# A change to a kernel

A Trainium2 kernel in raw Bass. Each change is traced through the code before it is run; then its result is given, and at the end why.

## The inputs

From the reference program:

~~~python
kernel_name = 'mk_early_fusion_d1_tok_img768_r4_4321bd'
~~~

The reference program's inputs, by name, type and shape:

~~~text
x: float32 [4, 3, 64, 64]
txt: float32 [4, 128, 192]
L0_tok_conv_w: float32 [192, 3, 4, 4]
L0_tok_conv_b: float32 [192]
L0_tok_k_w: float32 [96, 192]
L0_tok_k_b: float32 [96]
L0_tok_v_w: float32 [96, 192]
L0_tok_v_b: float32 [96]
L0_tok_q_w: float32 [96, 192]
L0_tok_q_b: float32 [96]
L0_tok_proj_w: float32 [192, 96]
L0_tok_proj_b: float32 [192]
L0_attn_Wqkv: float32 [192, 576]
L0_attn_bqkv: float32 [576]
L0_attn_Wb1: float32 [192, 128]
L0_attn_Wb2: float32 [128, 60]
L0_attn_temperature: float32 [1]
L0_attn_Wproj: float32 [192, 192]
L0_attn_bproj: float32 [192]
L0_attn_ln_w: float32 [192]
L0_attn_ln_b: float32 [192]
L0_attn_mn_w: float32 [16]
L0_attn_mn_b: float32 [16]
L0_ffn_router_w: float32 [8, 192]
L0_ffn_w1: float32 [8, 512, 192]
L0_ffn_w2: float32 [8, 192, 512]
~~~

## The kernel

This version passes the check below. Parts that the changes do not touch are left out, as marked.

~~~python
from contextlib import ExitStack
from math import log, prod
import concourse.bass as bass
from concourse import mybir
ALU = mybir.AluOpType
ACT = mybir.ActivationFunctionType
F32 = mybir.dt.float32
F16 = mybir.dt.float16
BF16 = mybir.dt.bfloat16
I32 = mybir.dt.int32
U32 = mybir.dt.uint32
AX_X = mybir.AxisListType.X
P = 128
B = 4
NI = 256
D = 192
DC = D // 2
KD = 96
NP1 = 3 * 4 * 4 + 1
CT = 3
T = B * CT
IT = NI // P
H = 12
DH = D // H
# ... lines 25 to 28 left out
VS = 64.0
# ... lines 30 to 33 left out
E = 8
# ... lines 35 to 39 left out
STEP = 8
LAG = 2
assert (NS - LEAD) % STEP == 0
WIN = STEP + LAG
# ... lines 44 to 46 left out
WS = 256.0
# ... lines 48 to 54 left out
EPS = 1e-5
# ... lines 56 to 61 left out
def build(nc, A, x2_dram, y_dram, out):
    with ExitStack() as ctx:
        def sb(name, shape, dt=F32):
            return ctx.enter_context(nc.sbuf_tensor(name, shape, dt))
        def sem(name):
            return ctx.enter_context(nc.semaphore(name))
        bank = [ctx.enter_context(nc.psum_tensor(f"bank{i}", [P, 512], F32)) for i in range(8)]
# ... lines 69 to 83 left out
        wtok, btok, pjt = parts_of("first_place", (DC, 2, 3 * KD), (1, 3 * KD), (KD, D))
# ... lines 85 to 89 left out
        (x2,) = parts_of("second_place", (P, 2, CT * D))
        x2 = x2.rearrange("p b (c d) -> p b c d", d=D)
        xn, eb, th, g1, g1T, xs = parts_of("third_place", (P, 2, D), (P, 2, 2 * D), (P, 2, R), (P, 2, R), (P, 2, P), (P, 2 * D))
        xs = xs.bitcast(F16).rearrange("p (b n) -> p b n", b=2)
        osq, keep, ls, ex, pb, tmp, selsum, tot, inc, sel2 = parts_of(
            "third_place", (P, 2, H * DH), (P, E, T), (P, T, E), (P, T, E), (P, T, E), (P, T, E), (P, T, E), (P, E, T), (P, E, T), (P, 2 * T * E))
        osq = osq.rearrange("p v (h e) -> p v h e", e=DH)
# ... lines 97 to 103 left out
        before = sb("before", [P, P])
# ... lines 105 to 112 left out
        cwb = sb("cwb", [DC, 2, NP1])
# ... lines 114 to 126 left out
        hr = sb("hr", [P, T, D + E])
        h, raw = hr[:, :, 0:D], hr[:, :, D:D + E]
# ... lines 129 to 132 left out
        wp = sb("wp", [DC + 1, 2, D + E])
        mnw = sb("mnw", [DC, 1])
        mnb = sb("mnb", [DC, 1])
        bp = sb("bp", [DC + 1, D])
        temp = sb("temp", [P, 1])
        htemp = sb("htemp", [P, 1])
        stat = sb("stat", [P, T, 6])
        mv = sb("mv", [P, T, 2])
        nwt = sb("nwt", [P, 6, CT * H])
# ... lines 142 to 151 left out
        wpT = [v[:].rearrange("p t h -> p (t h)")[0:DC, 0:2 * (DC + 1)].rearrange("p (k n) -> p k n", k=2) for v in (ga, gb)]
# ... lines 153 to 159 left out
        oT = sb("oT", [DC + 1, CT, 2, P])
        xr = sb("xr", [P, 2 * CT, 2 * D], F16)
        wr = sb("wr", [DC, 2, E])
        std = sb("std", [P, T])
        r2 = sb("r2", [P, T])
# ... lines 165 to 190 left out
        pow8 = sb("pow8", [1, WIN])
        packf = sb("packf", [1, len(WINDOWS), WIN])
# ... lines 193 to 226 left out
        s_step = sem("step")
# ... lines 228 to 272 left out
        s_t0_free = sem("t0_free")
        s_t1_full = sem("t1_full")
        s_t1_free = sem("t1_free")
        s_at_mm = sem("at_mm")
        s_athigh_ready = sem("athigh_ready")
        s_atlow_ready = sem("atlow_ready")
# ... lines 279 to 285 left out
        s_var_ready = sem("var_ready")
        s_ohat_ready = sem("ohat_ready")
        s_rstd_ready = sem("rstd_ready")
        s_x2_ready = sem("x2_ready")
# ... lines 290 to 295 stand in the diff
        s_w_loaded = [sem(f"w_loaded{i}") for i in range(2 * T // CT)]
        s_w_high = sem("w_high")
        s_w_low = sem("w_low")
        s_iota_ready = sem("iota_ready")
# ... lines 300 to 325 left out
        s_y_loaded = [[sem(f"y{k}_loaded{b}") for b in range(B)] for k in range(2)]
        s_gate_ready = sem("gate_ready")
        s_first_scaled = sem("first_scaled")
        s_first_added = sem("first_added")
# ... lines 330 to 349 stand in the diff
            ne = STG // width
            es = slice(0, ne) if half is None else slice(half * ne // 2, (half + 1) * ne // 2)
            wx_ = by_expert[:, e0 + es.start:e0 + es.stop, :]
            return (staging[n][:, 0:ne * width].rearrange("p (e c) -> p e c", c=width)[:, es, :],
                    wx_[:, :, high:high + width], wx_[:, :, low:low + width])
# ... lines 355 to 365 left out
        def _(sp):
# ... lines 367 to 369 left out
            def weights(n):
                kind, e0 = jobs[n]
                width = parts[kind][0]
                cols = STG // width * width
                w = A[kind][:, e0 * width:e0 * width + cols]
# ... lines 375 to 382 left out
            for dst, src_ in ((wq[:, :, 0:3 * D + R], A["wq"]), (lnw[:], A["lnw"]), (lnb[:], A["lnb"]), (bq, A["bqkv"]),
                             (wb2[:], A["wb2"]), (wp[0:DC, :, 0:D], A["wp"]), (mnw[:], A["mnw"]), (mnb[:], A["mnb"]),
                             (bp[DC:DC + 1, :], A["bproj"]), (temp[:], A["temp"]), (wr[:], A["wr"])):
# ... lines 386 to 393 left out
            for n in range(FIRST, len(jobs)):
# ... lines 395 to 397 left out
            for b in range(B):
                sp.wait_ge(s_xhi_ready, 2 * (b + 1))
                sp.wait_ge(s_xlo_ready, 2 * (b + 1))
# ... lines 401 to 413 left out
        def _(pool):
            step = [0]
            def link(ins):
                step[0] += 1
                ins.then_inc(s_pool_step, 1)
                pool.wait_ge(s_pool_step, step[0])
# ... lines 420 to 439 left out
            for dst, pattern, base, mul in ((iota_e, [[1, E]], -E, 0), (iota_p, [[1, P]], 0, 0), (iota_p16, [[1, P]], 0, 0),
                                            (row1, [[0, 1]], 1, 1), (choice1, [[1, 2 * T]], 1, 0)):
                pool.iota(dst[:], pattern, base=base, channel_multiplier=mul, allow_small_or_imprecise_dtypes=True).then_inc(s_iota_ready, 1)
# ... lines 443 to 459 left out
            def gated_values(b):
                w = slice(b * CT * H, (b + 1) * CT * H)
                g_ = gate1[:].rearrange("p t h -> p (t h)")[:, w]
                pool.tensor_tensor(v32[:, w, :], v32[:, w, :], g_.unsqueeze(2).broadcast_to([P, CT * H, DH]), ALU.mult).then_inc(s_gated, 1)
            def values_low(b):
                w = slice(b * CT * H, (b + 1) * CT * H)
                pool.wait_ge(s_vhigh_ready, b + 1)
                pool.tensor_tensor(vg[:, w, 1, 0:DH], v32[:, w, :], vg[:, w, 0, 0:DH], ALU.subtract).then_inc(s_vg_ready, 1)
            def rows_low(b):
                pool.wait_ge(s_xhi_ready, 2 * (b + 1))
                xrow, xf = xr[:, b % 2 * CT:(b % 2 + 1) * CT, :], x2[:, b % 2, :, :]
                pool.tensor_tensor(xrow[:, :, P:2 * P], xf[:, :, 0:P], xrow[:, :, 0:P], ALU.subtract).then_inc(s_xlo_ready, 1)
                pool.tensor_tensor(xrow[:, :, P + D:2 * D], xf[:, :, P:D], xrow[:, :, 2 * P:P + D], ALU.subtract).then_inc(s_xlo_ready, 1)
# ... lines 473 to 475 left out
            def normed_heads(b):
                pool.wait_ge(s_rstd_ready, b + 1)
                pool.tensor_tensor(o[:, b % 2], o[:, b % 2], nwt[:, 1, :].unsqueeze(2).broadcast_to([P, CT * H, DH]), ALU.mult).then_inc(s_ohat_ready, 1)
# ... lines 479 to 481 left out
            for t in range(1, T):
# ... lines 483 to 492 left out
                if t - 2 in rows_at:
                    pool.wait_ge(s_at_mm, 2 * t + 1)
                    rows_low(rows_at[t - 2])
# ... lines 496 to 524 left out
        def _(pe):
            pe.wait_ge(s_tok_loaded, 96)
            for i in range(3):
                w = slice(i * KD, (i + 1) * KD)
# ... lines 529 to 593 left out
            for j in range(2):
                pe.matmul(bank[7][:, D:D + E], ones[0:DC, :], wr[:, j, :], start=(j == 0), stop=(j == 1))
            for lo, hi, bk in ((0, 512, 4), (512, 3 * D, 7)):
                for c in range(2):
                    rows = P if c == 0 else D - P
                    mm = pe.matmul(bank[bk][0:1, 0:hi - lo], lnb[0:rows, c:c + 1], wq[0:rows, c, lo:hi], start=(c == 0), stop=(c == 1))
            mm.then_inc(s_lnb_mm, 1)
            for c in range(2):
                mm = pe.matmul(bank[7][DC:DC + 1, 0:D], mnb[:, 0:1], wp[0:DC, c, 0:D], start=(c == 0), stop=(c == 1))
# ... lines 603 to 612 left out
            for j in range(2):
                rows = DC + j
                for k in range(2):
                    c0 = (2 * j + k) * (DC + 1)
                    mm = pe.transpose(bank[7][0:DC, c0:c0 + rows], wp[0:rows, j, k * DC:(k + 1) * DC], ident[0:rows, 0:rows])
# ... lines 618 to 620 left out
            for j in range(2):
                rows = DC + j
                for k in range(2):
                    mm = pe.matmul(bank[7][0:rows, 400 + j * E:400 + (j + 1) * E], wpT[j][:, k, 0:rows], wr[:, k, :], start=(k == 0), stop=(k == 1))
# ... lines 625 to 635 left out
            def projected(out_, t, c0, c1):
                x_, w = xT[:, t % 2], w_half[:, :, :, c0:c1]
# ... lines 638 to 670 left out
            def heads_t(t):
# ... lines 672 to 675 left out
                for half, u, full, free in ((0, use0["tr", t], s_t0_full, s_t0_free), (1, use1["tr", t], s_t1_full, s_t1_free)):
# ... lines 677 to 695 left out
            def masked_scores(t, half):
                if t:
                    pe.wait_ge(s_atlow_ready, 4 * (t - 1) + 2 * half + 2)
# ... lines 699 to 705 left out
                if half == 0:
                    pe.wait_ge(s_t0_free, use0["tr", t] + 1)
                    pe.wait_ge(s_t1_free, use1["tr", t] + 1)
                for g in range(half * GB, (half + 1) * GB):
                    for i in range(HG):
                        r = slice(SLOT * i, SLOT * (i + 1))
# ... lines 712 to 728 left out
            def state_numerators(t):
# ... lines 730 to 734 left out
                if c:
                    pe.wait_ge(s_state_ready, 2 * b + c)
                    for g in range(G):
                        w = slice(g * HG * VE, (g + 1) * HG * VE)
# ... lines 739 to 742 left out
            def numerators(t, half):
                c = t % CT
                for n in (2 * half, 2 * half + 1):
                    i, g0 = n % 2, n // 2 * GB
                    pe.wait_ge(s_atlow_ready, 4 * t + n + 1)
# ... lines 748 to 753 left out
            def outputs_t(t):
                b, c = divmod(t, CT)
                pe.wait_ge(s_t0_free, use0["o", t])
                pe.wait_ge(s_ohat_ready, b + 1)
                for j in range(2):
                    mm = pe.transpose(bank[0][0:DC, j * P:(j + 1) * P],
                                      o[:, b % 2, c * H:(c + 1) * H, :].rearrange("p h e -> p (h e)")[:, j * DC:(j + 1) * DC], ident[:])
                mm.then_inc(s_t0_full, 1)
            def project(t):
                pe.wait_ge(s_t0_free, use0["o", t] + 1)
                pe.wait_ge(s_t1_free, use1["o", t])
                if t == 0:
                    pe.wait_ge(s_wpr_ready, 2)
                for j in range(2):
                    mm = pe.matmul(bank[1][:, 0:D + E], oT[0:DC + j, t % 2, j, :], wp[0:DC + j, j, :], start=(j == 0), stop=(j == 1))
                mm.then_inc(s_t1_full, 1)
# ... lines 770 to 774 left out
            for t in range(T + 1):
# ... lines 776 to 780 left out
                    heads_t(t + 2)
                if t < T:
                    numerators(t, 1)
                if t + 1 < T:
# ... lines 785 to 797 stand in the diff
                    c0 = i % 2 * 2 * P + j * P
# ... lines 799 to 820 stand in the diff
            pe.matmul(bank[0][:, 0:T * E], before[:], mv_, start=True, stop=True)
            pe.matmul(bank[0][:, T * E:2 * T * E], ones[:], mv_, start=True, stop=True).then_inc(s_rank_mm, 1)
            pe.wait_ge(s_onehot_ready, 2)
            for n in range(2 * T):
# ... lines 825 to 836 left out
            def weights(n, count=WIN):
                word = pe.value_load(expert[0:1, bass.ds(n, 1)], min_val=0, max_val=8 ** WIN - 1)
# ... lines 839 to 861 left out
            def down(i, k, w, first=False):
# ... lines 863 to 868 left out
                for m in range(MC):
                    c = slice(m * P, (m + 1) * P)
# ... lines 871 to 875 left out
            pe.wait_ge(s_w_low, len(jobs))
# ... lines 877 to 902 left out
        def _(act):
            def weights_high(n):
                w, high, _low = staged(n)
                act.wait_ge(s_w_loaded[n], 16 * (2 if jobs[n][0] == "w1b" else 1))
                act.activation(high, w, ACT.Copy, scale=WS).then_inc(s_w_high, 1)
            for dst, src_ in ((wq[0:DC, 0, 3 * D + R:], A["wr"][:, 0, :]), (wq[DC:P, 0, 3 * D + R:], A["wr"][0:P - DC, 1, :]),
                              (wq[0:D - P, 1, 3 * D + R:], A["wr"][P - DC:DC, 1, :]), (wq[D - P:P, 1, 3 * D + R:], A["wr"][P - DC:DC, 1, :])):
# ... lines 910 to 922 left out
            def softmax(b):
# ... lines 924 to 926 left out
                for n in range(IT):
                    i = b * IT + n
                    act.activation(prob[:, b % 2, n, :], bank[b % 2][:, n * NI:(n + 1) * NI], ACT.Exp, bias=nbias[:, i:i + 1],
                                   scale=KD ** -0.5, accum_out=rsum[:, i:i + 1]).then_inc(s_prob_ready, 1)
            def himg(b):
                act.wait_ge(s_himg_mm, b + 1)
                act.wait_ge(s_rinv_ready, b + 1)
                for n in range(IT):
                    i = b * IT + n
                    act.activation(h[:, b * CT + n, :], bank[5 + b % 2][:, n * D:(n + 1) * D], ACT.Copy, scale=rinv[:, i:i + 1]).then_inc(s_himg_ready, 1)
# ... lines 937 to 949 left out
            for j in range(2):
                act.activation(wpT[j][:, :, 0:DC + j], bank[7][0:DC, 2 * j * (DC + 1):2 * (j + 1) * (DC + 1)].rearrange("p (k n) -> p k n", k=2)[:, :, 0:DC + j],
                               ACT.Copy).then_inc(s_wpT_ready, 1)
            act.wait_ge(s_wpr_mm, 1)
            for j in range(2):
                act.activation(wp[0:DC + j, j, D:D + E], bank[7][0:DC + j, 400 + j * E:400 + (j + 1) * E], ACT.Copy).then_inc(s_wpr_ready, 1)
# ... lines 956 to 963 left out
            for t in range(T + 2):
                if t < T:
# ... lines 966 to 969 left out
                    act.activation(eb[:, t % 2, :], bank[2 + t % 2][:, 0:2 * D], ACT.Exp, bias=ln_fs[:, 0:1], scale=1.0 / FS).then_inc(s_exp_ready, 1)
# ... lines 971 to 975 left out
                    act.activation(th[:, t % 2, :], bank[4 + t % 2][:, D:D + R], ACT.Tanh, scale=sh[:, t:t + 1]).then_inc(s_tanh_ready, 1)
                    act.activation(v32[:, t * H:(t + 1) * H, :], bank[4 + t % 2][:, 0:D].rearrange("p (h e) -> p h e", e=DH), ACT.Copy,
                                   scale=1.0 / VS).then_inc(s_v_ready, 1)
# ... lines 979 to 983 left out
                if t >= 2:
                    act.wait_ge(s_pr_mm, t - 1)
                    act.activation(pr[:, t - 2, :], bank[7][:, 0:4 * H], ACT.Copy, scale=sh[:, t - 2:t - 1]).then_inc(s_pr_ready, 1)
# ... lines 987 to 992 left out
            def heads_t(t):
# ... lines 994 to 997 left out
                act.wait_ge(s_t0_full, use0["tr", t] + 1)
                act.activation(qT[:, t % 2, :], bank[0][:, 0:G * P // 2].bitcast(F16), ACT.Copy).then_inc(s_t0_free, 1)
                act.wait_ge(s_t1_full, use1["tr", t] + 1)
                act.activation(kT[:, t % 2, :], bank[1][:, 0:G * P // 2].bitcast(F16), ACT.Copy).then_inc(s_t1_free, 1)
            act.wait_ge(s_pr_ready, T)
            act.activation(ga[:], pr[:, :, 0:2 * H], ACT.Tanh, scale=0.5).then_inc(s_ga_ready, 1)
            act.activation(gb[:], pr[:, :, 2 * H:4 * H], ACT.Tanh).then_inc(s_ga_ready, 1)
            act.wait_ge(s_dph_ready, 1)
            act.activation(gd[:], gc[:], ACT.Sin, scale=PI / 4).then_inc(s_sin_ready, 1)
# ... lines 1007 to 1012 left out
            act.activation(gd[:], gc[:], ACT.Tanh, scale=0.25).then_inc(s_gate_tanh, 1)
            act.wait_ge(s_gate_tanh, 1)
            act.activation(gate1[:], gd[:], ACT.Tanh, scale=htemp[:, 0:1]).then_inc(s_gate_tanh, 1)
            for n in range(1, 4):
                scores_high(0, n)
            def values_high(b):
# ... lines 1019 to 1024 stand in the diff
                xrow, xf = xr[:, b % 2 * CT:(b % 2 + 1) * CT, :], x2[:, b % 2, :, :]
                act.activation(xrow[:, :, 0:P], xf[:, :, 0:P], ACT.Copy).then_inc(s_xhi_ready, 1)
                act.activation(xrow[:, :, 2 * P:P + D], xf[:, :, P:D], ACT.Copy).then_inc(s_xhi_ready, 1)
            def head_outputs(t):
                b, c = divmod(t, CT)
                act.wait_ge(s_num_mm, 4 * (t + 1))
                if t >= 2:
                    act.wait_ge(s_var_ready, t - 1)
                act.activation(osq[:, t % 2], num[:, :, 0:DH], ACT.Square)
                act.activation(o[:, b % 2, c * H:(c + 1) * H, :], num[:, :, 0:DH], ACT.Copy)
                act.activation(den_sq[:, b % 2, c * H:(c + 1) * H], num[:, :, DH], ACT.Square, bias=den_eps[:, 0:1], scale=EPS ** 0.5).then_inc(s_o_ready, 1)
            def state_high(t):
                act.wait_ge(s_state32, st_count(t) + 1)
                act.activation(st_half[:, t % 2, 0, :], state[:], ACT.Copy).then_inc(s_sthigh_ready, 1)
            values_high(0)
            heads_t(1)
            state_high(0)
            for t in range(T + 1):
                if t + 1 < T:
                    scores_high(t + 1, 0)
                    scores_high(t + 1, 1)
                if t + 2 < T:
                    heads_t(t + 2)
                if t < T:
                    head_outputs(t)
# ... lines 1050 to 1071 stand in the diff
            def silu(i, k, first=False):
                act.wait_ge(s_up_mm, i + 1)
                if not first:
                    act.wait_ge(s_low_ready, i - 1)
                    act.wait_ge(s_actT_mm, i - 1)
                act.activation(act32[:, k, :], bank[2 + k][:, :], ACT.Silu, scale=1.0 / WS).then_inc(s_act_ready, 1)
                act.activation(acth[:, k, :], bank[2 + k][:, :], ACT.Silu, scale=1.0 / WS).then_inc(s_high_ready, 1)
# ... lines 1079 to 1093 left out
            for b in SUM_SHARED:
                act.wait_ge(s_y_loaded[0][b], 16)
                for t in range(b * CT, (b + 1) * CT):
                    act.activation(yt[0][:, t, :], yt[0][:, t, :], ACT.Copy, scale=gate[:, 0, t:t + 1]).then_inc(s_first_scaled, 1)
        @block.vector
        def _(dve):
            step = [0]
            def link(ins):
                step[0] += 1
                ins.then_inc(s_step, 1)
                dve.wait_ge(s_step, step[0])
            def after(ins):
# ... lines 1106 to 1113 stand in the diff
                dve.wait_ge(s_step, n)
                n = after(dve.tensor_scalar(yi, yi, -1.0, RSQRT_MAGIC, ALU.mult, ALU.add))
                for i in range(3):
                    yield
                    dve.wait_ge(s_step, n)
                    n = after(dve.tensor_tensor(sq, y, y, ALU.mult))
                    yield
                    dve.wait_ge(s_step, n)
                    n = after(dve.scalar_tensor_tensor(out=sq, in0=sq, scalar=-0.5, in1=a, op0=ALU.mult, op1=ALU.mult))
                    yield
                    dve.wait_ge(s_step, n)
                    if i == 2 and ready is not None:
                        dve.scalar_tensor_tensor(out=y, in0=sq, scalar=1.5, in1=y, op0=ALU.add, op1=ALU.mult).then_inc(ready, 1)
                        return
                    n = after(dve.scalar_tensor_tensor(out=y, in0=sq, scalar=1.5, in1=y, op0=ALU.add, op1=ALU.mult))
                yield
                dve.wait_ge(s_step, n)
# ... lines 1131 to 1133 left out
            dve.memset(oT[DC:DC + 1, :, :, :], 1.0).then_inc(s_ones_ready, 1)
            link(dve.memset(vg[:, :, 0, DH:VE], 1.0))
            link(dve.memset(vg[:, :, 1, DH:VE], 0.0))
            link(dve.memset(den_eps[:], EPS ** 0.5 * 1e-6 * FS ** 2))
# ... lines 1138 to 1141 left out
            def weights_low(n, halves=(0, 1)):
                dve.wait_ge(s_w_high, n + 1)
                for half in halves:
                    w, high, low = staged(n, half)
                    ins = dve.scalar_tensor_tensor(out=low, in0=w, scalar=WS, in1=high, op0=ALU.mult, op1=ALU.subtract)
                if half == 1:
                    ins.then_inc(s_w_low, 1)
            def negmax(b):
                dve.wait_ge(s_score_mm, b + 1)
                i = b * IT
                link(dve.tensor_reduce(nmax[:, i:i + IT], bank[b % 2][:, :].rearrange("p (n m) -> p n m", n=IT), AX_X, ALU.max, negate=True))
                dve.tensor_scalar(nbias[:, i:i + IT], nmax[:, i:i + IT], KD ** -0.5, None, ALU.mult).then_inc(s_nbias_ready, 1)
            weights_low(0)
            negmax(0)
            negmax(1)
            def centred(values, mean, ready):
                heads = values.rearrange("p (h e) -> p h e", e=DH)
                link(dve.tensor_reduce(mean, heads, AX_X, ALU.add))
                dve.scalar_tensor_tensor(out=heads, in0=mean.unsqueeze(2).broadcast_to([values.shape[0], H, DH]), scalar=-1.0 / DH,
                                         in1=heads, op0=ALU.mult, op1=ALU.add).then_inc(ready, 1)
            def biases():
# ... lines 1163 to 1165 left out
                dve.tensor_tensor(wp[DC:DC + 1, 1, 0:D], bank[7][DC:DC + 1, 0:D], bp[DC:DC + 1, :], ALU.add).then_inc(s_wp_ready, 1)
                n = after(dve.tensor_tensor(bq[:, 0:512], bank[4][0:1, 0:512], bq[:, 0:512], ALU.add))
                n = after(dve.tensor_tensor(bq[:, 512:3 * D], bank[7][0:1, 0:3 * D - 512], bq[:, 512:3 * D], ALU.add))
                dve.wait_ge(s_step, n)
                for w, scale in ((slice(0, 2 * D), FS), (slice(2 * D, 3 * D), VS)):
                    n = after(dve.tensor_scalar(bq[:, w], bq[:, w], scale, None, ALU.mult))
                n = after(dve.tensor_scalar(htemp[:], temp[:], 0.1, 2.0, ALU.max, ALU.min))
                dve.wait_ge(s_step, n)
# ... lines 1174 to 1177 left out
                n = after(dve.scalar_tensor_tensor(out=wrows, in0=sums, scalar=-1.0 / D, in1=wrows, op0=ALU.mult, op1=ALU.add))
                dve.scalar_tensor_tensor(out=wr[:], in0=sums[0:DC], scalar=-1.0 / D, in1=wr[:], op0=ALU.mult, op1=ALU.add).then_inc(s_wr_ready, 1)
                dve.wait_ge(s_step, n)
                dve.tensor_scalar(wrows, wrows, RS, None, ALU.mult).then_inc(s_wq_ready, 1)
                n = after(dve.tensor_scalar(htemp[:], htemp[:], 0.5, None, ALU.mult))
            def weight_scales():
                for c in range(2):
                    n = after(dve.tensor_scalar(wq[:, c, 2 * D:3 * D], wq[:, c, 2 * D:3 * D], lnw[:, c:c + 1], VS, ALU.mult, ALU.mult))
                    dve.tensor_scalar(wq[:, c, 0:2 * D], wq[:, c, 0:2 * D], lnw[:, c:c + 1], FS, ALU.mult, ALU.mult).then_inc(s_wq_ready, 1)
                    dve.tensor_scalar(wp[0:DC, c, 0:D], wp[0:DC, c, 0:D], mnw[:, 0:1], None, ALU.mult).then_inc(s_wp_ready, 1)
                    dve.wait_ge(s_step, n)
                    centred(wq[:, c, 2 * D:3 * D], vmean[:, c, :], s_wq_ready)
            def moments(t, src):
                link(dve.bn_stats(stat[:, t, :], src))
                link(dve.bn_aggr(mv[:, t, :], stat[:, t, :]))
            def two_norms(t0, t1):
                n = t1 - t0
                a, r = nwt[:, 0, 0:2 * n], nwt[:, 1, 0:2 * n]
                link(dve.tensor_scalar(a[:, 0:n], mv[:, t0:t1, 1], EPS, None, ALU.add))
                link(dve.scalar_tensor_tensor(out=a[:, n:2 * n], in0=a[:, 0:n], scalar=EPS, in1=mv[:, t0:t1, 1], op0=ALU.mult, op1=ALU.add))
                for _ in rsqrt_steps(r, a, 2 * n):
                    pass
                dve.tensor_copy(r12[:, t0:t1], r[:, n:2 * n])
                dve.tensor_tensor(std[:, t0:t1], a[:, n:2 * n], r[:, n:2 * n], ALU.mult)
                dve.scalar_tensor_tensor(out=nmr[:, t0:t1], in0=mv[:, t0:t1, 0], scalar=-1.0, in1=r[:, n:2 * n], op0=ALU.mult, op1=ALU.mult)
                link(dve.tensor_tensor(a[:, 0:n], r[:, 0:n], a[:, n:2 * n], ALU.mult))
                link(dve.scalar_tensor_tensor(out=sh[:, t0:t1], in0=a[:, 0:n], scalar=0.5, in1=r[:, n:2 * n], op0=ALU.mult, op1=ALU.mult))
# ... lines 1205 to 1218 left out
            weights_low(1)
            weights_low(2, (0,))
            prob_t(0)
            prob_t(1)
            weights_low(2, (1,))
            weights_low(3)
# ... lines 1225 to 1274 left out
            for i, full, free in ((0, s_t0_full, s_t0_free), (1, s_t1_full, s_t1_free)):
                dve.wait_ge(full, 1)
                dve.tensor_copy(qkT[:, i, :].bitcast(F16)[:, 0:G * P], bank[i][:, 0:G * P // 2].bitcast(F16)).then_inc(free, 1)
            def scores_low(t, n):
                i, g0 = n % 2, n // 2 * GB
                dve.wait_ge(s_athigh_ready, 4 * t + n + 1)
                dve.scalar_tensor_tensor(out=at_half[:, 1, i, g0:g0 + GB, :], in0=bank[2 + n][:, 0:GB * P].rearrange("p (g l) -> p g l", g=GB), scalar=0.0,
                                         in1=at_half[:, 0, i, g0:g0 + GB, :], op0=ALU.max, op1=ALU.subtract).then_inc(s_atlow_ready, 1)
# ... lines 1283 to 1290 left out
            link(dve.tensor_scalar(gc[:], gc[:], 2.0, -1.0, ALU.mult, ALU.add))
            dve.tensor_tensor(gc[:], gc[:], ga[:, :, 0:H], ALU.mult).then_inc(s_cos_ready, 1)
            scores_low(0, 0)
            dve.wait_ge(s_gate_tanh, 2)
            link(dve.tensor_scalar(gate1[:], gate1[:], 0.5, 1.5, ALU.mult, ALU.add))
# ... lines 1296 to 1324 stand in the diff
                dve.wait_ge(s_step, n)
                if b < B - 1:
                    if b:
                        dve.wait_ge(s_ohat_ready, b)
                    for _ in rsqrt_steps(r, va, CT * H, s_rstd_ready):
                        yield
                    return
                yield from rsqrt_steps(r, va, (c1 - c0) * H)
                if c0 == 0:
                    dve.wait_ge(s_ohat_ready, b)
                dve.tensor_tensor(ob, ob, r.unsqueeze(2).broadcast_to([P, (c1 - c0) * H, DH]), ALU.mult).then_inc(s_ohat_ready, 1)
            def tile_sum(tt):
                u = use1["o", tt]
                dve.wait_ge(s_t1_full, u + 1)
                dve.tensor_tensor(hr[:, tt, :], bank[1][:, 0:D + E], hr[:, tt, :], ALU.add).then_inc(s_t1_free, 1)
                yield
                dve.wait_ge(s_t1_free, u + 1)
                n = after(dve.bn_stats(stat[:, tt, :], h[:, tt, :]))
                yield
                dve.wait_ge(s_step, n)
                n = after(dve.bn_aggr(mv[:, tt, :], stat[:, tt, :]))
                yield
                dve.wait_ge(s_step, n)
            def go_on(chain):
                next(chain, None)
            def finish(chain):
                for _ in chain:
                    pass
# ... lines 1353 to 1356 left out
                    dve.wait_ge(s_state_ready, n)
                dve.tensor_tensor(state[:], bank[7][:, 0:H * VE],
                                  headmask[:].rearrange("p g h e -> p (g h e)"), ALU.mult).then_inc(s_state32, 1)
            for n in range(1, 4):
                scores_low(0, n)
# ... lines 1362 to 1373 stand in the diff
                        scores_low(t + 1, n)
# ... lines 1375 to 1421 stand in the diff
                yield
                dve.wait_ge(s_step, n)
                n = after(dve.tensor_reduce(mx, eq, AX_X, ALU.min))
                yield
                dve.wait_ge(s_step, n)
                n = after(dve.tensor_tensor(dst, be(iota_e[:]), bt(mx), ALU.is_equal))
                yield
                dve.wait_ge(s_step, n)
            def selection():
                n = after(dve.tensor_reduce(mx, raw, AX_X, ALU.max))
                yield
                dve.wait_ge(s_step, n)
                n = after(dve.tensor_tensor(ls, raw, bt(mx), ALU.subtract))
                yield
                dve.wait_ge(s_step, n)
                n = after(dve.tensor_scalar(tmp, ls, 0.0, None, ALU.is_equal))
                yield
                dve.wait_ge(s_step, n)
                yield from first_of(tmp, sel[:, 0, :, :])
                n = after(dve.scalar_tensor_tensor(out=pb, in0=sel[:, 0, :, :], scalar=-1e30, in1=ls, op0=ALU.mult, op1=ALU.add))
                yield
                dve.wait_ge(s_step, n)
                n = after(dve.tensor_reduce(mx, pb, AX_X, ALU.max))
                yield
                dve.wait_ge(s_step, n)
                n = after(dve.tensor_tensor(tmp, pb, bt(mx), ALU.is_equal))
                yield
                dve.wait_ge(s_step, n)
                yield from first_of(tmp, sel[:, 1, :, :])
                dve.tensor_tensor(selsum, sel[:, 0, :, :], sel[:, 1, :, :], ALU.add).then_inc(s_sel_ready, 1)
            def last_rows():
                n = after(dve.bn_stats(stat[:, T - 1, :], h[:, T - 1, :]))
                yield
                dve.wait_ge(s_step, n)
                for t in range(PT, T):
# ... lines 1457 to 1463 stand in the diff
            dve.tensor_tensor(ex, ls, bt(r2[:]), ALU.mult).then_inc(s_ls_ready, 1)
            dve.wait_ge(s_rank_mm, 1)
            link(dve.tensor_copy(tot, bank[0][:, T * E:2 * T * E].rearrange("p (t e) -> p e t", e=E)))
            flat = lambda v: v.rearrange("p e t -> p (e t)")
            link(dve.tensor_tensor_scan(flat(inc), flat(keep), flat(tot), 0.0, ALU.mult, ALU.add))
            n_tiles = after(dve.tensor_scalar(cnti[:], inc[:, :, T - 1], float(P - 1), None, ALU.add))
            n_before = after(dve.tensor_tensor(tot, inc, tot, ALU.subtract))
            dve.wait_ge(s_step, n_tiles)
            n_tiles = after(dve.tensor_scalar(cnti[:], cnti[:], 7, None, ALU.logical_shift_right))
            dve.wait_ge(s_step, n_before)
            n_before = after(dve.tensor_tensor(tmp, bank[0][:, 0:T * E].rearrange("p (t e) -> p t e", e=E), tot.rearrange("p e t -> p t e"), ALU.add))
            dve.wait_ge(s_step, n_tiles)
# ... lines 1476 to 1478 left out
            link(dve.scalar_tensor_tensor(out=tmp, in0=be(cnt[:, 2, :]), scalar=float(P), in1=tmp, op0=ALU.mult, op1=ALU.add))
            both = [P, 2, T, E]
            link(dve.tensor_tensor(sel2, sel[:], tmp.unsqueeze(1).broadcast_to(both), ALU.mult))
            link(dve.tensor_reduce(slot[:], sel2, AX_X, ALU.add))
# ... lines 1483 to 1495 left out
            link(dve.tensor_reduce(expf[:], passed, AX_X, ALU.add))
            dve.wait_ge(s_src_mm, 1)
            link(dve.tensor_copy(src[:, 0:2, :].rearrange("p v j -> p (v j)"), bank[2][:, 0:2 * NSP]))
            link(dve.scalar_tensor_tensor(out=src[:, 2, :], in0=src[:, 1, :], scalar=float(P), in1=src[:, 0, :], op0=ALU.mult, op1=ALU.add))
            link(dve.tensor_scalar(src[:, 3, :], src[:, 0, :], 0.0, NO_TOKEN, ALU.is_equal, ALU.mult))
            link(dve.tensor_tensor(src[:, 2, :], src[:, 2, :], src[:, 3, :], ALU.add))
            dve.tensor_scalar(dst_row[:], src[:, 2, :], -float(P + 1), None, ALU.add).then_inc(s_rows_ready, 1)
            link(dve.tensor_scalar(src[:, 3, :], src[:, 2, :], float(NTOK + P + 1), -float(NTOK), ALU.is_ge, ALU.mult))
            link(dve.tensor_tensor(src[:, 3, :], src[:, 3, :], src[:, 2, :], ALU.add))
            dve.tensor_scalar(tok_row[:], src[:, 3, :], -float(P + 1), None, ALU.add).then_inc(s_rows_ready, 1)
            link(dve.tensor_scalar(expf[:], expf[:], float(E - 1), None, ALU.min))
            for n, i in enumerate(WINDOWS):
                ins = dve.tensor_tensor(packf[:, n, :], expf[:, i:i + WIN], pow8[:], ALU.mult)
            link(ins)
            link(dve.tensor_reduce(packs[:], packf[:].rearrange("p n (a k) -> p n a k", a=2), AX_X, ALU.add))
            link(dve.tensor_copy(packi[:], packs[:]))
            link(dve.tensor_scalar(packi[:, :, 1], packi[:, :, 1], 3 * WIN // 2, None, ALU.logical_shift_left))
            dve.tensor_tensor(expert[:], packi[:, :, 0], packi[:, :, 1], ALU.bitwise_or).then_inc(s_expert_ready, 1)
            dve.wait_ge(s_ex_ready, 1)
# ... lines 1515 to 1520 stand in the diff
                    dve.wait_ge(s_up_mm, i - 1)
                dve.tensor_copy(xe[:, k, :], bank[k][:, 0:3 * P // 2].bitcast(F16)).then_inc(s_xe_ready, 1)
            def low(i, k, first=False):
                dve.wait_ge(s_high_ready, i + 1)
# ... lines 1525 to 1532 left out
            def result(i, k, rnd=None):
                dve.wait_ge(s_down_mm, i + 1)
                if rnd is not None:
# ... lines 1536 to 1540 left out
            dve.tensor_reduce(imp[:], bank[5][:, 0:T * E].rearrange("p (t e) -> p e t", e=E), AX_X, ALU.add).then_inc(s_imp_ready, 1)
# ... lines 1542 to 1562 left out
            for k, ek, bk in ((0, e1, b1), (1, e2, b2)):
                link(dve.tensor_tensor(ls, sel[:, k, :, :], ex, ALU.mult))
                link(dve.tensor_reduce(ek, ls, AX_X, ALU.add))
                link(dve.tensor_tensor(ls, sel[:, k, :, :], be(imp[:]), ALU.mult))
                link(dve.tensor_reduce(bk, ls, AX_X, ALU.add))
            link(dve.tensor_tensor(e1, e1, b2, ALU.mult))
            link(dve.tensor_tensor(e2, e2, b1, ALU.mult))
# ... lines 1570 to 1574 left out
            for b in SUM_ORDER:
                ts = range(b * CT, (b + 1) * CT)
                if b in SUM_SHARED:
                    dve.wait_ge(s_first_added, SUM_SHARED.index(b) + 1)
                else:
                    dve.wait_ge(s_y_loaded[0][b], 16)
                    for t in ts:
                        n = after(dve.scalar_tensor_tensor(out=h[:, t, :], in0=yt[0][:, t, :], scalar=gate[:, 0, t:t + 1], in1=h[:, t, :],
                                                           op0=ALU.mult, op1=ALU.add))
                    dve.wait_ge(s_step, n)
                dve.wait_ge(s_y_loaded[1][b], 16)
                for t in ts:
                    dve.scalar_tensor_tensor(out=h[:, t, :], in0=yt[1][:, t, :], scalar=gate[:, 1, t:t + 1], in1=h[:, t, :],
                                             op0=ALU.mult, op1=ALU.add).then_inc(s_sum_ready, 1)
def kernel(**inputs):
    import numpy as np
    import concourse.bacc as _bacc
    from concourse.bass_utils import run_bass_kernel_spmd as _run
    a = {k: np.asarray(v) for k, v in inputs.items()}
    f32 = np.float32
    two = lambda w: np.ascontiguousarray(w.reshape(2, DC, -1).transpose(1, 0, 2))
# ... lines 1596 to 1600 left out
    lay = {
# ... lines 1602 to 1614 left out
        "wp": two(a["L0_attn_Wproj"]),
        "mnw": np.tile(a["L0_attn_mn_w"], DC // DH)[:, None],
        "mnb": np.tile(a["L0_attn_mn_b"], DC // DH)[:, None],
# ... lines 1618 to 1633 left out
~~~

## The check

Each version is built for the chip and then run in the instruction-level simulator with its race detector on. The run must end, and the outputs must be finite and agree with the reference within bounds. A version can fail by a data race, a semaphore race, a deadlock, NaN or inf, wrong values, a read of memory that it has not written, or a refusal by the build. The simulator fills memory that was never written with NaN and refuses most reads of bytes that still belong to an earlier tile.

## Change 1, to the kernel above

~~~diff
--- before.py
+++ after.py
@@ -290,6 +290,8 @@
         s_last_oT_mm = sem("last_oT_mm")
         s_last_oT = sem("last_oT")
         s_last_proj = sem("last_proj")
+        s_pair_proj = sem("pair_proj")
+        s_r2_ready = sem("r2_ready")
         s_xhi_ready = sem("xhi_ready")
         s_xlo_ready = sem("xlo_ready")
         s_x2_stored = [sem(f"x2_stored{i}") for i in range(2)]
@@ -330,20 +332,20 @@
         s_sum_ready = sem("sum_ready")
         s_out_done = sem("out_done")
         PT = T - CT
-        rows_at = {CT * b + 8: b for b in range(B - 2)}
+        rows_at = {8: 0}
         st_count = lambda t: t // CT * 2 + t % CT
-        def turns(lag):
+        def turns(lag, n):
             order = [("tr", 0), ("tr", 1)]
             for t in range(T + 2):
-                order += [("tr", t + 2)] * (t + 2 < T) + [("o", t - lag)] * (0 <= t - lag < PT)
+                order += [("tr", t + 2)] * (t + 2 < T) + [("o", t - lag)] * (0 <= t - lag < n)
             return {k: n for n, k in enumerate(order)}
-        use0, use1 = turns(4), turns(5)
+        use0, use1 = turns(4, PT), turns(5, PT - 2)
         parts = {"w1a": (FI, P, W1H, W1L), "w1b": (FI, P, W1BH, W1BL), "w2": (MC * D, P, W2H, W2L)}
         jobs = [(k, e0) for k in parts for e0 in range(0, E, STG // parts[k][0])]
         FIRST = 4
         staging = [late[:, n * STG:(n + 1) * STG] if n < FIRST else early[:, n % 2 * STG:(n % 2 + 1) * STG] for n in range(len(jobs))]
         high_at = {0: 4, 3: 5, 5: 6, 8: 7}
-        low_at = {2: 4, 5: 5, 7: 6, 10: 7}
+        low_at = {2: 4, 5: 5, 7: 6}
         def staged(n, half=None):
             kind, e0 = jobs[n]
             width, _rows, high, low = parts[kind]
@@ -785,13 +787,12 @@
                     masked_scores(t + 1, 1)
                 if 0 <= t - 4 < PT:
                     outputs_t(t - 4)
-                if 0 <= t - 5 < PT:
+                if 0 <= t - 5 < PT - 2:
                     project(t - 5)
                 if t + 1 < T:
                     if (t + 1) % CT < 2:
                         state_step(t + 1)
                     state_numerators(t + 1)
-            project(PT - 1)
             def last_outputs_t(i):
                 mm = None
                 for j in range(2):
@@ -799,22 +800,28 @@
                     mm = pe.transpose(bank[2 + i // 2][0:DC, c0:c0 + P],
                                       o[:, (B - 1) % 2, i * H:(i + 1) * H, :].rearrange("p h e -> p (h e)")[:, j * DC:(j + 1) * DC], ident[:])
                 return mm
-            def last_project(i):
+            def project_to(place, rows):
                 mm = None
                 for j in range(2):
-                    mm = pe.matmul(bank[4 + i // 2][:, i % 2 * (D + E):(i % 2 + 1) * (D + E)], oT[0:DC + j, i, j, :], wp[0:DC + j, j, :], start=(j == 0), stop=(j == 1))
+                    mm = pe.matmul(place, rows[0:DC + j, j, :], wp[0:DC + j, j, :], start=(j == 0), stop=(j == 1))
                 return mm
+            def column(bk, n):
+                return bank[bk][:, n * (D + E):(n + 1) * (D + E)]
+            pe.wait_ge(s_atlow_ready, 4 * T)
+            pe.wait_ge(s_t0_free, use0["o", PT - 1] + 1)
+            project_to(column(5, 0), oT[:, (PT - 2) % 2])
+            project_to(column(5, 1), oT[:, (PT - 1) % 2]).then_inc(s_pair_proj, 1)
             pe.wait_ge(s_ohat_ready, B)
-            pe.wait_ge(s_atlow_ready, 4 * T)
             last_outputs_t(0)
             last_outputs_t(1).then_inc(s_last_oT_mm, 1)
             pe.wait_ge(s_last_oT, 1)
-            last_project(0)
-            last_project(1).then_inc(s_last_proj, 1)
+            project_to(column(4, 0), oT[:, 0])
+            project_to(column(4, 1), oT[:, 1]).then_inc(s_last_proj, 1)
             pe.wait_ge(s_ohat_ready, B + 1)
             last_outputs_t(2).then_inc(s_last_oT_mm, 1)
             pe.wait_ge(s_last_oT, 2)
-            last_project(2).then_inc(s_last_proj, 1)
+            pe.wait_ge(s_t1_free, len(use1))
+            project_to(column(1, 0), oT[:, 2]).then_inc(s_last_proj, 1)
             pe.wait_ge(s_sel_ready, 1)
             pe.wait_ge(s_ones_ready, 1)
             mv_ = selsum.rearrange("p t e -> p (t e)")
@@ -1019,6 +1026,11 @@
                 act.wait_ge(s_gated, b + 1)
                 act.activation(vg[:, b * CT * H:(b + 1) * CT * H, 0, 0:DH], v32[:, b * CT * H:(b + 1) * CT * H, :], ACT.Copy).then_inc(s_vhigh_ready, 1)
             def rows_high(b):
+                act.wait_ge(s_r2_ready, (1, 2, 2, 3)[b])
+                if b >= 2:
+                    act.wait_ge(s_xlo_ready, 2 * (b - 1))
+                for t in range(b * CT, (b + 1) * CT):
+                    act.activation(x2[:, b % 2, t % CT, :], h[:, t, :], ACT.Identity, bias=nwt[:, 4, t:t + 1], scale=r2[:, t:t + 1]).then_inc(s_x2_ready, 1)
                 act.wait_ge(s_x2_ready, (b + 1) * CT)
                 if b >= 2:
                     act.wait_ge(s_x2_stored[b % 2], 16)
@@ -1050,22 +1062,22 @@
                 if t + 1 < T:
                     scores_high(t + 1, 2)
                     scores_high(t + 1, 3)
-                    if (t + 1) % CT < 2:
-                        state_high(t + 1)
                 if 0 <= t - 4 < PT:
                     act.wait_ge(s_t0_full, use0["o", t - 4] + 1)
                     act.activation(oT[0:DC, (t - 4) % 2, :, :].rearrange("p c n -> p (c n)"), bank[0][0:DC, 0:2 * P], ACT.Copy).then_inc(s_t0_free, 1)
+                if t + 1 < T and (t + 1) % CT < 2:
+                    state_high(t + 1)
                 if t in high_at:
                     weights_high(high_at[t])
                 if t % CT == 1 and t // CT + 1 < B:
                     values_high(t // CT + 1)
                 if t - 1 in rows_at:
                     rows_high(rows_at[t - 1])
-            act.wait_ge(s_t1_full, len(use1))
+            act.wait_ge(s_pair_proj, 1)
             for i, w in ((0, 4 * P), (1, 2 * P)):
                 act.wait_ge(s_last_oT_mm, i + 1)
                 act.activation(oT[0:DC, 2 * i:2 * i + w // (2 * P), :, :].rearrange("p b c n -> p (b c n)"), bank[2 + i][0:DC, 0:w], ACT.Copy).then_inc(s_last_oT, 1)
-            for b in range(B - 2, B):
+            for b in range(1, B):
                 rows_high(b)
             act.wait_ge(s_ls_ready, 1)
             act.activation(ex, ex, ACT.Exp).then_inc(s_ex_ready, 1)
@@ -1106,8 +1118,8 @@
                 step[0] += 1
                 ins.then_inc(s_step, 1)
                 return step[0]
-            def rsqrt_steps(y, a, w, ready=None):
-                sq = nwt[:, 5, 0:w]
+            def rsqrt_steps(y, a, w, ready=None, sq=None):
+                sq = nwt[:, 5, 0:w] if sq is None else sq
                 yi = y.bitcast(I32)
                 n = after(dve.tensor_scalar(yi, a.bitcast(I32), 1, None, ALU.logical_shift_right))
                 yield
@@ -1296,29 +1308,23 @@
             first = slice(0, CT * H)
             dve.tensor_tensor(v32[:, first, :], v32[:, first, :], gate1[:].rearrange("p t h -> p (t h)")[:, first].unsqueeze(2).broadcast_to([P, CT * H, DH]),
                               ALU.mult).then_inc(s_gated, 1)
-            def second_norm(b):
-                t0 = b * CT
-                va, r, nm = nwt[:, 2, 0:CT], r2[:, t0:t0 + CT], nwt[:, 4, 0:CT]
-                n = after(dve.tensor_scalar(va, mv[:, t0:t0 + CT, 1], EPS, None, ALU.add))
-                yield
-                dve.wait_ge(s_step, n)
-                yield from rsqrt_steps(r, va, CT)
-                n = after(dve.scalar_tensor_tensor(out=nm, in0=mv[:, t0:t0 + CT, 0], scalar=-1.0, in1=r, op0=ALU.mult, op1=ALU.mult))
-                yield
-                dve.wait_ge(s_step, n)
-                if b >= 2:
-                    dve.wait_ge(s_xlo_ready, 2 * (b - 1))
-                for cc in range(CT):
-                    dve.tensor_scalar(x2[:, b % 2, cc, :], h[:, t0 + cc, :], r[:, cc:cc + 1], nm[:, cc:cc + 1],
-                                      ALU.mult, ALU.add).then_inc(s_x2_ready, 1)
+            def second_norm(b0, b1):
+                ts = slice(b0 * CT, b1 * CT)
+                n_ = (b1 - b0) * CT
+                va, r, nm = nwt[:, 2, 0:n_], r2[:, ts], nwt[:, 4, ts]
+                n = after(dve.tensor_scalar(va, mv[:, ts, 1], EPS, None, ALU.add))
+                yield
+                dve.wait_ge(s_step, n)
+                yield from rsqrt_steps(r, va, n_, sq=nwt[:, 2, T:T + n_])
+                dve.scalar_tensor_tensor(out=nm, in0=mv[:, ts, 0], scalar=-1.0, in1=r, op0=ALU.mult, op1=ALU.mult).then_inc(s_r2_ready, 1)
             def head_var(t):
                 b, c = divmod(t, CT)
                 dve.wait_ge(s_o_ready, t + 1)
-                dve.tensor_reduce(nwt[:, 0, c * H:(c + 1) * H], osq[:, t % 2], AX_X, ALU.add).then_inc(s_var_ready, 1)
+                dve.tensor_reduce(nwt[:, 3 * (b % 2), c * H:(c + 1) * H], osq[:, t % 2], AX_X, ALU.add).then_inc(s_var_ready, 1)
             def head_norm(b, c0=0, c1=CT):
                 w = slice(c0 * H, c1 * H)
                 ob = o[:, b % 2, w, :]
-                va, r = nwt[:, 0, w], nwt[:, 1, w]
+                va, r = nwt[:, 3 * (b % 2), w], nwt[:, 1, w]
                 dve.wait_ge(s_var_ready, b * CT + c1)
                 n = after(dve.scalar_tensor_tensor(out=va, in0=va, scalar=1.0 / DH, in1=den_sq[:, b % 2, w], op0=ALU.mult, op1=ALU.add))
                 yield
@@ -1362,12 +1368,29 @@
             dve.wait_ge(s_vhigh_ready, 1)
             dve.tensor_tensor(vg[:, first, 1, 0:DH], v32[:, first, :], vg[:, first, 0, 0:DH], ALU.subtract).then_inc(s_vg_ready, 1)
             state_product(0)
+            def together(one, other):
+                for _ in one:
+                    go_on(other)
+            def pair_sum():
+                ts = slice(PT - 2, PT)
+                dve.wait_ge(s_pair_proj, 1)
+                n = after(dve.tensor_tensor(hr[:, ts, :], bank[5][:, 0:2 * (D + E)].rearrange("p (t d) -> p t d", t=2), hr[:, ts, :], ALU.add))
+                yield
+                dve.wait_ge(s_step, n)
+                for t in range(PT - 2, PT):
+                    n = after(dve.bn_stats(stat[:, t, :], h[:, t, :]))
+                    yield
+                dve.wait_ge(s_step, n)
+                for t in range(PT - 2, PT):
+                    n = after(dve.bn_aggr(mv[:, t, :], stat[:, t, :]))
+                yield
+                dve.wait_ge(s_step, n)
+            chain = iter(())
             for t in range(T):
-                chain = iter(())
                 if t and t % CT == 0:
                     chain = head_norm(t // CT - 1)
                 if t in rows_at:
-                    chain = second_norm(rows_at[t])
+                    chain = second_norm(rows_at[t], rows_at[t] + 1)
                 go_on(chain)
                 if t + 1 < T:
                     for n in range(2):
@@ -1375,47 +1398,49 @@
                         go_on(chain)
                 if t in low_at:
                     weights_low(low_at[t])
-                finish(chain)
                 if t + 1 < T:
                     head_var(t)
+                    if t == T - 2:
+                        chain = head_norm(B - 1, 0, CT - 1)
+                    go_on(chain)
                     if (t + 1) % CT < 2:
                         state_product(t + 1)
+                        go_on(chain)
                     for n in range(2, 4):
                         scores_low(t + 1, n)
+                        go_on(chain)
                 if t >= 5:
-                    finish(tile_sum(t - 5))
+                    together(tile_sum(t - 5), chain)
+                if t != T - 2:
+                    finish(chain)
+                if t == 1:
+                    dve.memset(keep, 1.0)
+                    dve.wait_ge(s_iota_ready, 5)
+                    for k in range(WIN // 2):
+                        n_const = after(dve.memset(pow8[:].rearrange("p (a k) -> p a k", a=2)[:, :, k], float(8 ** k)))
+                    dve.wait_ge(s_step, n_const)
+                    link(dve.memset(keep[:, :, 0:1], 0.0))
             def bt(v, n=E):
                 return v.unsqueeze(2).broadcast_to([P, T, n])
             def be(v):
                 return v.unsqueeze(1).broadcast_to([P, T, E])
-            def together(one, other):
-                for _ in one:
-                    go_on(other)
-            chain = head_norm(B - 1, 0, CT - 1)
-            go_on(chain)
-            together(chain, tile_sum(PT - 2))
-            dve.wait_ge(s_iota_ready, 5)
-            link(dve.memset(keep, 1.0))
-            link(dve.memset(keep[:, :, 0:1], 0.0))
-            for k in range(WIN // 2):
-                ins = dve.memset(pow8[:].rearrange("p (a k) -> p a k", a=2)[:, :, k], float(8 ** k))
-            link(ins)
+            def pair_rows():
+                yield from pair_sum()
+                yield from second_norm(1, B - 1)
             head_var(T - 1)
-            chain = head_norm(B - 1, CT - 1, CT)
-            go_on(chain)
-            together(chain, tile_sum(PT - 1))
-            chain = second_norm(B - 2)
-            go_on(chain)
-            go_on(chain)
+            rows = pair_rows()
+            together(head_norm(B - 1, CT - 1, CT), rows)
             width = D + E
             dve.wait_ge(s_last_proj, 1)
-            link(dve.tensor_tensor(hr[:, PT:T - 1, :], bank[4][:, 0:2 * width].rearrange("p (t d) -> p t d", t=2), hr[:, PT:T - 1, :], ALU.add))
+            n_last = after(dve.tensor_tensor(hr[:, PT:T - 1, :], bank[4][:, 0:2 * width].rearrange("p (t d) -> p t d", t=2), hr[:, PT:T - 1, :], ALU.add))
+            go_on(rows)
+            dve.wait_ge(s_step, n_last)
             for t in range(PT, T - 1):
-                go_on(chain)
                 dve.bn_stats(stat[:, t, :], h[:, t, :])
-            finish(chain)
+                go_on(rows)
+            finish(rows)
             dve.wait_ge(s_last_proj, 2)
-            link(dve.tensor_tensor(hr[:, T - 1, :], bank[5][:, 0:width], hr[:, T - 1, :], ALU.add))
+            link(dve.tensor_tensor(hr[:, T - 1, :], bank[1][:, 0:width], hr[:, T - 1, :], ALU.add))
             mx, e1, e2, b1, b2, rs, z = (small[:, n, :] for n in range(7))
             def first_of(eq, dst):
                 n = after(dve.tensor_tensor(eq, eq, be(iota_e[:]), ALU.mult))
@@ -1457,7 +1482,7 @@
                     n = after(dve.bn_aggr(mv[:, t, :], stat[:, t, :]))
                 yield
                 dve.wait_ge(s_step, n)
-                yield from second_norm(B - 1)
+                yield from second_norm(B - 1, B)
             chain = last_rows()
             together(selection(), chain)
             finish(chain)
@@ -1515,6 +1540,7 @@
             link(dve.tensor_reduce(z, ex, AX_X, ALU.add))
             link(dve.reciprocal(rs, z))
             dve.tensor_tensor(pb, ex, bt(rs), ALU.mult).then_inc(s_pb_ready, 1)
+            weights_low(len(jobs) - 1)
             def rows_t(i, k, first=False):
                 dve.wait_ge(s_xe_mm, i + 1)
                 if not first:
~~~

### Trace

1. The diff in order.
   - New semaphores `s_pair_proj` and `s_r2_ready`.
   - `rows_at` becomes {8: 0}, `use1` becomes `turns(5, PT - 2)`, and job 7 leaves `low_at`.
   - PE: `project` stops at tile 6. Tiles 7 and 8 go to bank 5, tiles 9 and 10 to bank 4, tile 11 to bank 1.
   - ACT: `rows_high` computes `x2` itself from `r2` and `nwt[:, 4, t]`. `state_high` moves below the `oT` copy, and the tail waits on `s_pair_proj`.
   - DVE: `rsqrt_steps` takes `sq`, `second_norm` covers several batches, and the head variance alternates between `nwt` rows 0 and 3.
   - DVE loop: the chain is finished late, `head_norm(3, 0, 2)` starts at t = 10, and the `keep` and `pow8` memsets move to t = 1.
   - DVE tail: `pair_sum`, reordered sums, and `weights_low(7)` near the end.

2. Counts: T = 12, PT = 9. `use1` has 12 "tr" entries and 7 "o" entries (tiles 0..6), so `len(use1)` is 19. The last is ("o", 6) at 18, and `tile_sum(6)` at t = 11 frees it to 19. `pe.wait_ge(s_t1_free, len(use1))` therefore holds bank 1 until that read is done. The loop calls `tile_sum(t - 5)` for tiles 0..6, which matches `project`.

3. Bank 5: could PE write it while score readers remain? `pe.wait_ge(s_atlow_ready, 4 * T)` is 48, the last `scores_low(11, 3)`, and that op itself waits for the ACT high half. The two columns take 400 of 512 words. The second column's start flag clears written bits only after the first group is complete, which is harmless per the Trainium skill's PSUM page. `pair_sum` reads after `s_pair_proj`. Closed.

4. `oT` slots: tile 7 sits in slot 1 and tile 8 in slot 0. `s_t0_free` at `use0["o", 8] + 1` covers both copies. ACT rewrites slots 0 and 1 only after `act.wait_ge(s_pair_proj, 1)`, which follows both projections on PE. The `oT` copy of tile 8 waits for a transpose issued after `project(6)`, and matmuls complete in program order. Closed.

5. `x2` on ACT: `s_r2_ready` reaches 1 for batch 0, 2 for batches 1 and 2 together, and 3 for batch 3, matching `(1, 2, 2, 3)[b]`. Columns of `nwt[:, 4, ts]` and `r2` are disjoint between calls. Slot reuse waits on `s_xlo_ready` 2 and 4 for batches 2 and 3. Self-ordering is closed by `act.wait_ge(s_x2_ready, (b + 1) * CT)`. Pool's calls for batches 1 to 3 are in left-out lines. The old key 11 would have needed Pool's t = 13, outside `range(1, T)`, so batch 1 was already handled elsewhere.

6. Row 2 of `nwt`: `va` uses at most columns 0..5 and `sq` columns 12..17, so they do not meet. `head_norm` uses `sq` in row 5, so interleaved chains do not share scratch. Variance rows: while `head_norm(2)` works on row 0 at t = 9, `head_var(9)` writes row 3. Closed.

7. Row 1 of `nwt` is still shared by all batches: `va, r = nwt[:, 3 * (b % 2), w], nwt[:, 1, w]`. Pool reads it in `normed_heads`: `nwt[:, 1, :].unsqueeze(2)...` followed by `.then_inc(s_ohat_ready, 1)`. Is every rewrite ordered after that read? For batches 1 and 2, `dve.wait_ge(s_ohat_ready, b)` stands before `rsqrt_steps(r, va, CT * H, s_rstd_ready)`. For batch 3 the order is `yield from rsqrt_steps(r, va, (c1 - c0) * H)` first, and only then `if c0 == 0: dve.wait_ge(s_ohat_ready, b)`.

8. How the old order covered batch 3: the chain was created after the loop, past `finish(tile_sum(6))`. That sum waits on project(6), whose transposes follow `pe.wait_ge(s_ohat_ready, 3)`. So Pool's read for batch 2 had finished.

9. Now by hand. At t = 9, `finish(chain)` ends `head_norm(2)`, raising `s_rstd_ready` to 3, and Pool may begin reading row 1. At t = 10, `head_var(10)` runs, the chain becomes `head_norm(3, 0, 2)`, and the first `go_on` writes `va` only. Here t + 1 = 11 and 11 % 3 = 2, so no `state_product`. After `scores_low(11, 2)` the next `go_on` issues `tensor_scalar(yi, ...)`, writing `nwt[:, 1, 0:24]`. The wait on `s_ohat_ready` 3 comes many yields later.

10. Could another DVE wait before that point imply Pool's read?
   - `tile_sum(4)` at t = 9 needs outputs of batch 1 only, `s_ohat_ready` 2. `tile_sum(5)` is also batch 1 and comes later.
   - `head_var(10)` waits `s_o_ready` 11, from ACT `head_outputs(10)`, which waits `s_num_mm` 44 and `s_var_ready` 9.
   - `scores_low(11, 2)` needs ACT and PE `masked_scores(11, 1)`, which precedes `outputs_t(6)` in PE's t = 10. PE's wait for ohat 3 is therefore not yet passed.
   - `state_numerators(10)` waits `s_state_ready` 7; whoever raises that is in left-out lines. If Pool raises it, only `normed_heads(2)` placed before it would give an order. `state_product(10)` runs before the t = 9 finish, and its wait on `s_state_ready` could then stall instead.
   
   No printed line orders the write.

11. Remaining places, briefly. `keep` overlaps the earlier `eb` storage by offset (384). At t = 1 all exps are past on ACT, but the last `eb` readers are left out. `weights_low(7)` reaches `s_w_low` 8 before any result, and its wait on `s_w_high` was met in ACT's t = 8. The chain begun at t = 10 survives into t = 11, since 11 % 3 is 2 and 11 is not in `rows_at`. It is finished there, before `head_var(11)`.

12. Weighing: counts, banks and most new accesses close. Row 1 of `nwt` is rewritten at t = 10 with nothing printed between Pool's batch-2 read and DVE's write. Being a missing order rather than a value error, it should surface as a race. A deadlock through left-out Pool lines is a lesser possibility. Forecast: a data race.

Verdict before the run: it fails with a data race (chance of passing: 14 in 100).

### Result

The version failed with a data race.

~~~text
RaceCondition: Single-core race (core 0)
WRITE(nwt) without proper synchronization with prior op READ(nwt) which is Pool instruction #79, but this WRITE is only synchronized with Pool instructions through #78.
Prior Instruction I-254 :  PL TensorTensor wait:S[rstd_ready]>=3 out=[dt.float32@first_place_set:[[1152, 128], [1, 576]]] in=[dt.float32@first_place_set:[[1152, 128], [1, 576]], dt.float32@nwt_set+36:[[216, 128], [1, 36], [0, 16]]] op=AluOpType.mult  update:S[ohat_ready]++1
Current Instruction I-5470 : DVE TensorScalarPtr wait:S[step]>=154 out=[dt.int32@nwt_set+36:[[216, 128], [1, 24]]] in=[dt.int32@nwt_set+108:[[216, 128], [1, 24]], 1] op0=AluOpType.logical_shift_right reverse0=False op1=AluOpType.bypass reverse1=False apply_transpose=False is_tensor_scalar_addr=False is_scalar_tensor_tensor=False is_tensor_tensor_scan=False negate_second_output=False  update:S[step]++1
~~~

## Trying a fix

Steps 7 and 9 found this fault: Pool I-254 reads `nwt` row 1 (offset 36) for batch 2, and DVE I-5470 writes its first 24 words. `s_rstd_ready` 3 starts that read and `s_ohat_ready` 3 ends it, so that wait is moved before batch 3's `rsqrt_steps`.

~~~diff
--- before.py
+++ after.py
@@ -1336,7 +1336,7 @@
                         yield
                     return
-                yield from rsqrt_steps(r, va, (c1 - c0) * H)
                 if c0 == 0:
                     dve.wait_ge(s_ohat_ready, b)
+                yield from rsqrt_steps(r, va, (c1 - c0) * H)
                 dve.tensor_tensor(ob, ob, r.unsqueeze(2).broadcast_to([P, (c1 - c0) * H, DH]), ALU.mult).then_inc(s_ohat_ready, 1)
             def tile_sum(tt):
~~~

The moved wait puts every row 1 write of batch 3 after Pool's read, and no count changes. DVE now blocks at t = 10 before `scores_low(11, 3)`. Pool's read needs `s_rstd_ready` 3, raised at t = 9, and the message shows Pool #78 already ordered, so a deadlock is unlikely. The reordered tail and the late `weights_low(7)` over left-out storage could still hide a second fault. Chance of passing: 77 in 100.

The patched version passed the check.

The pass confirms the earlier wait and shows no second fault or deadlock in the simulator; the patched version was not run on a chip. The patch cures the fault by moving an existing wait. It gives up the overlap of Pool's batch-2 multiply with batch 3's `rsqrt_steps`; a separate result row for batch 3 in a larger `nwt`, with `normed_heads` reading row 1 only for earlier batches, would be another place to mend.

## Why change 1 failed

Another engine's last read of a shared row must be ordered before the first overwrite of what it reads, by a direct wait or through another dependency; an order that stands only before the result is used is too late. Before the change, `finish(tile_sum(6))` supplied this order ahead of the late wait, as step 8 says. The Trainium skill (The Big Picture) calls unsynchronised access to the same memory a real hazard, so a chip could scale batch 2 by overwritten values; whether the timing meets there is not run.

The trace in hindsight. Steps 7 to 9 decided it and hold.

Step 10 left open whether the unseen raiser of `s_state_ready` gives an order; the message settles that it does not, since DVE's order stops one Pool instruction short of the read. Step 5 on Pool's remaining `rows_low` calls and step 11 on the last `eb` readers before the `keep` memset rested on left-out lines. The patched version keeps both arrangements and shows no such fault in the simulator, nor the deadlock mentioned in step 12.

To carry over. When a generator's work is started earlier in a loop, check for each shared scratch row that the first write is still ordered after the other engine's last read, by a direct wait or through another dependency, and which dependency used to supply that order.
